# A change to a kernel

A Trainium2 kernel in raw Bass. Each change is traced through the code before it is run; then its result is given, and at the end why.

## The inputs

From the reference program:

~~~python
kernel_name = 'mk_xattn_ffn_d1_seqx_r2_9a55a3'
~~~

The reference program's inputs, by name, type and shape:

~~~text
x: float32 [2, 2048, 512]
ctx_1024: float32 [2, 77, 512]
L0_xattn_Wq: float32 [512, 512]
L0_xattn_bq: float32 [512]
L0_xattn_Wk: float32 [512, 512]
L0_xattn_bk: float32 [512]
L0_xattn_Wv: float32 [512, 512]
L0_xattn_bv: float32 [512]
L0_xattn_Wo: float32 [512, 512]
L0_xattn_bo: float32 [512]
L0_ffn_Wg: float32 [512, 2048]
L0_ffn_bg: float32 [2048]
L0_ffn_Wu: float32 [512, 2048]
L0_ffn_bu: float32 [2048]
L0_ffn_Wd: float32 [2048, 512]
L0_ffn_bd: float32 [512]
L0_ffn_Wq: float32 [512, 512]
L0_ffn_keys: float32 [4, 64, 2, 64]
L0_ffn_down_embed: float32 [2048, 512]
L0_ffn_up_embed: float32 [2048, 512]
~~~

## The kernel

This version passes the check below.

~~~python
import math
from contextlib import ExitStack
import concourse.bass as bass
from concourse import mybir
B, T, D = 2, 2048, 512
S, NH, E = 77, 16, 32
F = 2048
NEXP, H, NK, TOP = 2048, 4, 64, 8
P = 128
EPS = 1e-5
KD = D // P
FB = F // P
EB = NEXP // P
IB = P // NK
ST = 512
TT = ST // P
NST = B * T // ST
HG = P // E
SW = HG * S
NS = NH * S
NC = -(-NS // P)
PAIRS = [(c, g) for g in range(KD) for c in range((g * SW) // P, ((g + 1) * SW - 1) // P + 1)]
NV = len(PAIRS) * P
NX = NEXP // NK
RING = 3
ATT_PACE, RET_PACE = 1.0, 1.35
MIX = "MM" + 5 * "EEM" + 3 * "MME" + 3 * "ME"
LEAD = 8
SECOND = 4 * D
SLOT = SECOND + 2 * D
FAR = -3.0e38
class Engine:
    def __init__(self, engine, sem):
        self.engine, self.sem, self.count, self.seen = engine, sem, 0, {}
    def wait(self, *tokens):
        for t in tokens:
            if t is None:
                continue
            sem, value = t
            if self.seen.get(id(sem), 0) < value:
                self.seen[id(sem)] = value
                self.engine.wait_ge(sem, value)
    def do(self, make, *tokens):
        self.wait(*tokens)
        self.count += 1
        make(self.engine).then_inc(self.sem, 1)
        return (self.sem, self.count)
    def quiet(self, make, *tokens):
        self.wait(*tokens)
        make(self.engine)
    def last(self):
        return (self.sem, self.count) if self.count else None
class Dma:
    def __init__(self, sem):
        self.sem, self.count = sem, 0
    def start(self, eng, out, in_, *tokens):
        eng.wait(*tokens)
        self.count += 16
        eng.engine.dma_start(out, in_).then_inc(self.sem, 16)
        return (self.sem, self.count)
def program(nc, x, ctx_in, aWq, abq, aWk, abk, aWv, abv, aWo, abo,
            Wg, bg, Wu, bu, Wd, bd, rWq, rkeys, down, up, out):
    f32, f32r, bf16 = mybir.dt.float32, mybir.dt.float32r, mybir.dt.bfloat16
    ALU, ACT, AX = mybir.AluOpType, mybir.ActivationFunctionType, mybir.AxisListType
    stack = ExitStack()
    with stack:
        def sb(name, shape, dt=f32):
            return stack.enter_context(nc.sbuf_tensor(name, shape, dt))
        def sem(name):
            return stack.enter_context(nc.semaphore(name))
        PE, DVE = Engine(nc.tensor, sem("s_tensor")), Engine(nc.vector, sem("s_vector"))
        ACTE, POOL = Engine(nc.scalar, sem("s_scalar")), Engine(nc.gpsimd, sem("s_pool"))
        SP = Engine(nc.sync, None)
        def dma(name):
            return Dma(sem(name))
        bank = [stack.enter_context(nc.psum_tensor(f"bank{i}", [P, 512], f32)) for i in range(8)]
        bank_free = [[] for _ in range(8)]
        def f(ap):
            return ap.bitcast(f32)
        def take_bank(*banks):
            for b in banks:
                PE.wait(*bank_free[b])
                bank_free[b] = []
        def mm(o, l, r, first, final, loose=False):
            PE.quiet(lambda e: e.matmul(o, l, r, start=first, stop=final, skip_group_check=loose))
        def mm_end(o, l, r, first, final, *tokens, loose=False):
            return PE.do(lambda e: e.matmul(o, l, r, start=first, stop=final, skip_group_check=loose), *tokens)
        def three(o, lH, lL, rH, rL, first, final, loose=False):
            mm(o, lH, rH, first, False, loose=loose)
            mm(o, lH, rL, False, False, loose=loose)
            return mm_end(o, lL, rH, False, final, loose=loose)
        def flip(b, col, src, *tokens, rows=P, cols=P):
            return PE.do(lambda e: e.transpose(bank[b][0:cols, col:col + rows], src, ident[0:rows, 0:rows]),
                         *tokens)
        def part(src, high, low, *tokens, col=None):
            if col is None:
                th = ACTE.do(lambda e: e.activation(high, src, ACT.Copy), *tokens)
                tl = DVE.do(lambda e: e.tensor_tensor(low, src, f(high), ALU.subtract), th)
            else:
                th = ACTE.do(lambda e: e.activation(high, src, ACT.Identity, bias=col), *tokens)
                tl = DVE.do(lambda e: e.scalar_tensor_tensor(low, src, col, f(high), ALU.add, ALU.subtract), th)
            return th, tl
        kv_dram = nc.dram_tensor("kv_scratch", (B, P, 2 * NS + 2 * NV), f32).ap()
        wq_dram = nc.dram_tensor("wq_scratch", (KD, P, 2, KD, P), f32).ap()
        wo_dram = nc.dram_tensor("wo_scratch", (P, 2 * KD * D), f32).ap()
        w2_dram = nc.dram_tensor("w2_scratch", (P, 2 * KD * D), f32).ap()
        mlp_dram = nc.dram_tensor("mlp_scratch", (FB, P, SLOT), f32).ap()
        exp_dram = nc.dram_tensor("expert_scratch", (EB, P, 4 * D), f32).ap()
        x1_dram = nc.dram_tensor("x1_scratch", (2, P, TT, D), f32).ap()
        ident = sb("ident", [P, P])
        bias_col = sb("bias_col", [P, 2 * KD + 2 * FB])
        bo_row, bd_row = sb("bo_row", [P, D]), sb("bd_row", [P, D])
        iota = sb("iota", [P, NK, TOP], bf16)
        bound = sb("bound", [P, 1])
        t_id0 = POOL.do(lambda e: e.memset(ident[:, :], 0.0))
        t_id = POOL.do(lambda e: e.affine_select(out=ident[:, :], in_=ident[:, :], compare_op=ALU.not_equal,
                                                 fill=1.0, base=0, pattern=[[-1, P]], channel_multiplier=1), t_id0)
        POOL.do(lambda e: e.iota(iota[:, :, :], pattern=[[1, NK], [0, TOP]], base=0, channel_multiplier=0,
                                 allow_small_or_imprecise_dtypes=True))
        POOL.do(lambda e: e.memset(bound[:, :], (TOP - 0.5) * math.log(2.0)))
        xt = sb("xt", [P, TT, D])
        early = ExitStack()
        def tmp(name, shape, dt=f32):
            return early.enter_context(nc.sbuf_tensor(name, shape, dt))
        d_const, d_kv, d_image = dma("s_const"), dma("s_kv"), dma("s_image")
        d_pieces, d_ctx, d_keys = dma("s_pieces"), dma("s_ctx"), dma("s_keys")
        mats = {"k": aWk, "v": aWv, "q": aWq, "o": aWo, "2": rWq}
        wraw = {n: tmp(f"raw_{n}", [P, KD, D]) for n in mats}
        d_mat = {n: dma(f"s_raw_{n}") for n in mats}
        braw = tmp("braw", [P, P])
        bv_row = tmp("bv_row", [P, D])
        craw = tmp("craw", [P, B, D])
        t_c = d_ctx.start(SP, craw[0:S, :, :], ctx_in.rearrange("b s d -> s b d"))
        d_x = dma("s_x")
        x_v = x.rearrange("b (s t p) d -> (b s) p t d", t=TT, p=P)
        t_mat = {"k": d_mat["k"].start(SP, wraw["k"][:, :, :], aWk.rearrange("(k p) n -> p k n", p=P))}
        nb = 2 * KD + 2 * FB
        at = 0
        for src, n in ((abq, KD), (abk, KD), (bg, FB), (bu, FB)):
            d_const.start(SP, braw[at:at + n, :], src.rearrange("(n p) -> n p", p=P))
            at += n
        for dst, src in ((bo_row, abo), (bd_row, bd), (bv_row, abv)):
            t_b = d_const.start(SP, dst[:, :], src.unsqueeze(0).to_broadcast([P, D]))
        for n in ("v", "q", "o", "2"):
            t_mat[n] = d_mat[n].start(SP, wraw[n][:, :, :], mats[n].rearrange("(k p) n -> p k n", p=P))
        x_sent = {0: d_x.start(SP, xt[:, :, :], x_v[0])}
        kblk = tmp("kblk", [P, KD * P])
        keyT = tmp("keyT", [P, KD * P])
        rqT = tmp("rqT", [P, 2, KD * P])
        wkvT = tmp("wkvT", [P, 2, KD, D])
        cT = tmp("cT", [P, B, KD * S])
        vrow = tmp("vrow", [P, B, D])
        kbd = tmp("kbd", [P, NS])
        vexp = tmp("vexp", [P, NV])
        kbdH, kbdL = tmp("kbdH", [P, NS], f32r), tmp("kbdL", [P, NS], f32r)
        vexH, vexL = tmp("vexH", [P, NV], f32r), tmp("vexL", [P, NV], f32r)
        image = {n: (tmp(f"img{n}H", [P, KD, D], f32r), tmp(f"img{n}L", [P, KD, D], f32r)) for n in ("q", "o", "2")}
        t_kz = DVE.do(lambda e: e.memset(kblk[:, :], 0.0))
        t_f = flip(7, 0, braw[0:nb, :], t_b, t_id, rows=nb, cols=P)
        t_bias = DVE.do(lambda e: e.tensor_copy(bias_col[:, :], bank[7][:, 0:nb]), t_f)
        bank_free[7] = [t_bias]
        bq_c = [bias_col[:, k:k + 1] for k in range(KD)]
        bk_c = [bias_col[:, KD + k:KD + k + 1] for k in range(KD)]
        bg_c = [bias_col[:, 2 * KD + k:2 * KD + k + 1] for k in range(FB)]
        bu_c = [bias_col[:, 2 * KD + FB + k:2 * KD + FB + k + 1] for k in range(FB)]
        for q in range(KD):
            for r in range(2):
                p_, h = (2 * q + r) // H, (2 * q + r) % H
                t_kp = d_keys.start(SP, kblk[r * NK:(r + 1) * NK, q * P + r * NK:q * P + (r + 1) * NK],
                                    rkeys[h, :, p_, :], t_kz)
        for w, n in enumerate(("k", "v")):
            for k in range(KD):
                take_bank(k)
                for r in range(KD):
                    t_f = flip(k, r * P, wraw[n][:, r, k * P:(k + 1) * P], t_mat[n])
                if k % 2:
                    t_w = ACTE.do(lambda e: e.activation(wkvT[:, w, k, :], bank[k][:, :], ACT.Copy), t_f)
                else:
                    t_w = t_w0 = DVE.do(lambda e: e.tensor_copy(wkvT[:, w, k, :], bank[k][:, :]), t_f)
                bank_free[k] = [t_w]
            t_wT = [t_w, t_w0]
        for b_ in range(B):
            take_bank(4)
            for k in range(KD):
                t_f = flip(4, k * S, craw[0:S, b_, k * P:(k + 1) * P], t_c, rows=S, cols=P)
            t_cT = DVE.do(lambda e: e.tensor_copy(cT[:, b_, :], bank[4][:, 0:KD * S]), t_f)
            bank_free[4] = [t_cT]
            c3 = cT[:, b_, :].rearrange("p (k n) -> p k n", k=KD)
            take_bank(5)
            PE.wait(*t_wT)
            for k in range(KD):
                t_v = mm_end(bank[5][0:S, :], c3[:, k, :], wkvT[:, 1, k, :], k == 0, k == KD - 1, t_cT)
            t_v = DVE.do(lambda e: e.tensor_tensor(vrow[0:S, b_, :], bank[5][0:S, :], bv_row[0:S, :], ALU.add), t_v, t_b)
            bank_free[5] = [t_v]
            t_z = DVE.do(lambda e: e.memset(vexp[:, :], 0.0), ACTE.last())
            for h in range(NH):
                r = h * S
                while r < (h + 1) * S:
                    c = r // P
                    n = min((h + 1) * S, (c + 1) * P) - r
                    col = PAIRS.index((c, h // HG)) * P + (h % HG) * E
                    t_p = d_pieces.start(SP, vexp[r - c * P:r - c * P + n, col:col + E],
                                         vrow[r - h * S:r - h * S + n, b_, h * E:(h + 1) * E], t_v, t_z)
                    r += n
            t_k0 = DVE.do(lambda e: e.memset(kbd[:, :], 0.0), ACTE.last())
            for g in range(KD):
                b = 6 + g % 2
                take_bank(b)
                for k in range(KD):
                    t_k = mm_end(bank[b][:, 0:S], wkvT[:, 0, k, g * P:(g + 1) * P], c3[:, k, :], k == 0, k == KD - 1)
                for r in range(HG):
                    rows = slice(r * E, (r + 1) * E)
                    col = g * SW + r * S
                    t_kb = DVE.do(lambda e: e.tensor_scalar(
                        kbd[rows, col:col + S], bank[b][rows, 0:S], bk_c[g][rows, :], None, ALU.add), t_k, t_k0)
                bank_free[b] = [t_kb]
            t_saved = (d_kv.sem, d_kv.count) if b_ else None
            DVE.wait(t_saved)
            th, tl = part(kbd[:, :], kbdH[:, :], kbdL[:, :], t_kb, t_saved)
            o = 0
            for src in (kbdH, kbdL):
                d_kv.start(SP, kv_dram[b_, :, o:o + NS], f(src[:, :]), th, tl)
                o += NS
            th, tl = part(vexp[:, :], vexH[:, :], vexL[:, :], t_p)
            for src in (vexH, vexL):
                t_kv_saved = d_kv.start(SP, kv_dram[b_, :, o:o + NV], f(src[:, :]), th, tl)
                o += NV
        take_bank(4)
        for q in range(KD):
            t_f = flip(4, q * P, kblk[:, q * P:(q + 1) * P], t_kp)
        t_keyT = DVE.do(lambda e: e.tensor_copy(keyT[:, :], bank[4][:, :]), t_f)
        bank_free[4] = [t_keyT]
        for n in ("q", "o", "2"):
            imgH, imgL = image[n]
            for k in range(KD):
                b = k
                take_bank(b)
                if n != "2":
                    for r in range(KD):
                        t_f = flip(b, r * P, wraw[n][:, r, k * P:(k + 1) * P], t_mat[n])
                else:
                    bb = 4 + k % 2
                    take_bank(bb)
                    for q in range(KD):
                        t_f = flip(bb, q * P, wraw[n][:, k, q * P:(q + 1) * P], t_mat[n])
                    t_r = DVE.do(lambda e: e.tensor_copy(rqT[:, k % 2, :], bank[bb][:, :]), t_f)
                    bank_free[bb] = [t_r]
                    for q in range(KD):
                        c = slice(q * P, (q + 1) * P)
                        t_f = mm_end(bank[b][:, c], rqT[:, k % 2, c], keyT[:, c], True, True, t_r, t_keyT)
                th, tl = part(bank[b][:, :], imgH[:, k, :], imgL[:, k, :], t_f)
                bank_free[b] = [th, tl]
            for i, src in enumerate((imgH, imgL)):
                if n == "q":
                    for g in range(KD):
                        t_image = d_image.start(SP, wq_dram[g, :, i, :, :], f(src[:, :, g * P:(g + 1) * P]), th, tl)
                else:
                    dst = wo_dram if n == "o" else w2_dram
                    t_image = d_image.start(SP, dst[:, i * KD * D:(i + 1) * KD * D],
                                            f(src[:, :, :]).rearrange("p k n -> p (k n)"), th, tl)
        everyone = [PE.last(), DVE.last(), ACTE.last(), POOL.last(), t_image, t_kv_saved]
        for e in (PE, DVE, ACTE, POOL, SP):
            e.wait(*everyone)
        early.close()
        ROOM = [2 * KD * ST, 2 * KD * ST, 4 * ST]
        with ExitStack() as plain:
            z_plain0, z_plain1, narrow_plain = (
                plain.enter_context(nc.sbuf_tensor(f"plain{i}", [P, n], f32)) for i, n in enumerate(ROOM))
        z_plain = [z_plain0, z_plain1]
        z_room = [sb(f"zT{i}", [P, ROOM[i]], f32r) for i in range(2)]
        narrow = sb("narrow", [P, ROOM[2]], f32r)
        ring = [sb(f"ring{i}", [P, SLOT], f32r) for i in range(RING)]
        raw = [sb(f"raw{i}", [P, D]) for i in range(2)]
        keysH, keysL = sb("keysH", [P, NS], f32r), sb("keysL", [P, NS], f32r)
        valsH, valsL = sb("valsH", [P, NV], f32r), sb("valsL", [P, NV], f32r)
        zTs = [tuple(z[:, o:o + KD * ST].rearrange("p (k t) -> p k t", k=KD) for o in (0, KD * ST)) for z in z_room]
        wide = sb("wide", [P, 2 * KD * ST], f32r)
        qH = wide[:, 0:KD * ST].rearrange("p (k t) -> p k t", k=KD)
        qL = wide[:, KD * ST:2 * KD * ST].rearrange("p (k t) -> p k t", k=KD)
        turned = [(narrow[:, 2 * c * ST:(2 * c + 1) * ST], narrow[:, (2 * c + 1) * ST:(2 * c + 2) * ST]) for c in range(2)]
        sims = [narrow_plain[:, t * D:(t + 1) * D] for t in range(TT)]
        last_probs = sb("last_probs", [P, NS])
        zn = sb("zn", [P, D])
        result = [sb(f"result{i}", [P, D]) for i in range(2)] + raw
        gate = [sb(f"gate{i}", [P, ST]) for i in range(2)]
        hidH = [sb(f"hid{i}H", [P, ST], f32r) for i in range(2)]
        hidL = [sb(f"hid{i}L", [P, ST], f32r) for i in range(2)]
        dense = [sb(f"dense{i}", [P, TT * P]) for i in range(2)]
        kept = [sb(f"kept{i}", [P, TT * P], bf16) for i in range(1 + 2 * (H // 2))]
        spreadV, spreadG = sb("spreadV", [P, TT * P]), sb("spreadG", [P, TT * P])
        firsts = [sb(f"firsts{i}", [P, TT, H * NX]) for i in range(2)]
        seconds = [sb(f"seconds{i}", [P, TT, H * NK]) for i in range(2)]
        bounds = [sb(f"bounds{i}", [P, TT, H * NX], bf16) for i in range(2)]
        codes = [sb(f"codes{i}", [P, TT, H * NK * IB], bf16) for i in range(2)]
        clamps = sb("clamps", [P, 2, TT])
        stats = sb("stats", [P, 2, 6])
        mv = sb("mv", [P, TT, 2])
        std, rstd = sb("std", [P, TT]), sb("rstd", [P, TT])
        mx, den, rden = (sb(n, [P, NH]) for n in ("mx", "den", "rden"))
        HT, HC = H * TOP, H * TOP * TOP
        assert 2 * H * TOP * NX == H * TOP * NK
        top = sb("top", [P, 2 * HT])
        index = sb("index", [P, 2 * HT], mybir.dt.uint32)
        index_f = sb("index_f", [P, 2 * HT], bf16)
        cand = sb("cand", [P, HC])
        left = sb("left", [P, HC])
        weight = sb("weight", [P, HC])
        best, row, beyond, counted = (sb(n, [P, HT]) for n in ("best", "row", "beyond", "counted"))
        count = sb("count", [P, HT], bf16)
        total, inv = sb("total", [P, H]), sb("inv", [P, H])
        onehot = sb("onehot", [P, H * TOP * NX], bf16)
        NB = FB + EB
        MLP, EXPERT = 0, 1
        counters, mixed = {MLP: 0, EXPERT: 0}, []
        for letter in MIX:
            kind = MLP if letter == "M" else EXPERT
            mixed.append((kind, counters[kind]))
            counters[kind] += 1
        assert counters == {MLP: FB, EXPERT: EB}
        lead = [(MLP, j) for j in range(LEAD)]
        for j in range(EB):
            lead += [(EXPERT, j)] + ([(MLP, j + LEAD)] if j + LEAD < FB else [])
        order = lead + mixed * (NST - 1)
        d_ring = [dma(f"s_ring{i}") for i in range(RING)]
        d_second = [dma(f"s_second{i}") for i in range(RING)]
        d_save = [dma(f"s_save{i}") for i in range(RING)]
        d_raw = [dma(f"s_raw{i}") for i in range(2)]
        slot_ready, second_ready, slot_free, t_written, made = {}, {}, [None] * RING, {}, {}
        raw_free, raw_sent, raw_used = [[], []], [], [0]
        raw_order = []
        for kind, m in lead:
            cols = slice(m * P, (m + 1) * P)
            if kind == MLP:
                for W in (Wg, Wu):
                    raw_order.append([(lambda r: r[:, :].rearrange("p (k n) -> p k n", k=KD),
                                       W[:, cols].rearrange("(k p) n -> p k n", p=P))])
                raw_order.append([(lambda r: r[:, :], Wd[cols, :])])
            else:
                for W in (down, up):
                    raw_order.append([(lambda r, a=a: r[a:P:IB, :], W[m * P + a * NK:m * P + (a + 1) * NK, :])
                                      for a in range(IB)])
        def send_raw():
            n = len(raw_sent)
            if n < len(raw_order):
                for dst, src in raw_order[n]:
                    t_sent = d_raw[n % 2].start(SP, dst(raw[n % 2]), src, *raw_free[n % 2])
                raw_sent.append(t_sent)
        def make_slot(n):
            s = n % RING
            mlp, j = order[n][0] == MLP, order[n][1]
            firsts_ = 2 if mlp else 1
            tokens = []
            for c in range(firsts_ + 1):
                r = raw_used[0]
                raw_used[0] += 1
                high, low = (c * D, (firsts_ + c) * D) if c < firsts_ else (SECOND, SECOND + D)
                hi, lo = ring[s][:, high:high + D], ring[s][:, low:low + D]
                free = [slot_free[s], made.get(n - RING)]
                DVE.wait(*free)
                if not mlp and c == 0:
                    b = 5
                    take_bank(b)
                    for k in range(KD):
                        t_f = flip(b, k * P, raw[r % 2][:, k * P:(k + 1) * P], raw_sent[r])
                    th, tl = part(bank[b][:, :], hi, lo, t_f, *free)
                    bank_free[b] = [th, tl]
                    raw_free[r % 2] = [t_f]
                else:
                    src = raw[r % 2][:, :]
                    th = ACTE.do(lambda e: e.activation(hi, src, ACT.Copy), raw_sent[r], *free)
                    tl = POOL.do(lambda e: e.tensor_tensor(lo, src, f(hi), ALU.subtract), th, *free)
                    raw_free[r % 2] = [th, tl]
                tokens += [th, tl]
                send_raw()
                if c < firsts_:
                    yield
            slot_ready[n] = second_ready[n] = tokens
            dst = mlp_dram[j] if mlp else exp_dram[j]
            o = 2 * firsts_ * D
            d_save[s].start(SP, dst[:, 0:o], f(ring[s][:, 0:o]), *tokens)
            t_written[order[n]] = made[n] = d_save[s].start(SP, dst[:, o:o + 2 * D], f(ring[s][:, SECOND:SLOT]), *tokens)
        making = []
        def make_piece():
            if making and next(making[0], "done") == "done":
                making.pop(0)
        def fill_first(n, t_free):
            if NB <= n < NB * NST:
                s, (kind, j) = n % RING, order[n]
                src, o = (mlp_dram[j], 4 * D) if kind == MLP else (exp_dram[j], 2 * D)
                slot_ready[n] = [d_ring[s].start(SP, f(ring[s][:, 0:o]), src[:, 0:o],
                                                 t_free, t_written[order[n]], made.get(n - RING))]
        def fill_second(n):
            if n < NB:
                making.append(make_slot(n))
            elif n < NB * NST:
                s, (kind, j) = n % RING, order[n]
                src, o = (mlp_dram[j], 4 * D) if kind == MLP else (exp_dram[j], 2 * D)
                second_ready[n] = [d_second[s].start(SP, f(ring[s][:, SECOND:SLOT]), src[:, o:o + 2 * D],
                                                     slot_free[s], t_written[order[n]], made.get(n - RING))]
        out_v = out.rearrange("b (s t p) d -> (b s) p t d", t=TT, p=P)
        d_x1 = dma("s_x1")
        d_wq = [dma(f"s_wq{i}") for i in range(2)]
        d_wide = dma("s_wide")
        d_res = [dma(f"s_res{i}") for i in range(TT)]
        d_out = [dma(f"s_out{i}") for i in range(TT)]
        x1_saved, retrieved, spread_done = {}, {}, {}
        stats_used, zn_used = [[], []], [None, None]
        def statistics(t, *tokens):
            ts = DVE.do(lambda e: e.bn_stats(stats[:, t % 2, :], xt[:, t, :]), *tokens, *stats_used[t % 2])
            tm = DVE.do(lambda e: e.bn_aggr(mv[:, t, :], stats[:, t % 2, :]), ts, zn_used[0])
            stats_used[t % 2] = [tm]
            return tm
        def normalise(zT, tm, t_z, row, t_row):
            te = DVE.do(lambda e: e.tensor_scalar(std[:, :], mv[:, :, 1], EPS, None, ALU.add), tm, zn_used[0])
            tq = ACTE.do(lambda e: e.activation(std[:, :], std[:, :], ACT.Sqrt), te)
            yield
            t_std = DVE.do(lambda e: e.reciprocal(rstd[:, :], std[:, :]), tq)
            def centre(t):
                tz = zn_used[0] = DVE.do(lambda e: e.tensor_scalar(
                    zn[:, :], xt[:, t, :], mv[:, t, 0:1], rstd[:, t:t + 1], ALU.subtract, ALU.mult), t_std, zn_used[1])
                t_row.append(POOL.do(lambda e: e.tensor_tensor(xt[:, t, :], xt[:, t, :], row[:, :], ALU.add), tz))
                return tz
            tz = centre(0)
            yield
            for t in range(TT):
                b = 6 + t % 2
                take_bank(b)
                for k in range(KD):
                    zn_used[1] = flip(b, k * P, zn[:, k * P:(k + 1) * P], tz)
                t_f = zn_used[1]
                if t + 1 < TT:
                    tz = centre(t + 1)
                tok = slice(t * P, (t + 1) * P)
                src = bank[b][:, :].rearrange("p (k t) -> p k t", k=KD)
                th, tl = part(src, zT[0][:, :, tok], zT[1][:, :, tok], t_f)
                bank_free[b] = [th, tl]
                t_z.append([th, tl])
                yield
        def save_x1(i):
            x1_saved[i] = d_x1.start(SP, x1_dram[i % 2], xt[:, :, :], *attended[i][2])
        def send_x(i):
            x_sent[i] = d_x.start(SP, xt[:, :, :], x_v[i], x1_saved.get(i - 1), zn_used[0])
        def attention(i):
            zT = zTs[i % 2]
            t_x = x_sent.pop(i)
            if i % (NST // B) == 0:
                o = 0
                for dst, n in ((keysH, NS), (keysL, NS), (valsH, NV), (valsL, NV)):
                    d_kv.start(SP, f(dst[:, :]), kv_dram[i // (NST // B), :, o:o + n], PE.last())
                    o += n
            t_kv = (d_kv.sem, d_kv.count)
            def send_wq(g):
                c = (g % 2) * 2 * KD * P
                return d_wq[g % 2].start(SP, f(narrow[:, c:c + 2 * KD * P]),
                                         wq_dram[g].rearrange("p a k n -> p (a k n)"), PE.last(), sims_taken[0])
            t_wq = {g: send_wq(g) for g in range(2)}
            yield
            for t in range(TT):
                tm = statistics(t, t_x)
                if t % 2:
                    yield
            t_bo, t_z = [], []
            for _ in normalise(zT, tm, t_z, bo_row, t_bo):
                yield
            t_z = t_z[-1]
            for g in range(KD):
                b = 6 + g % 2
                take_bank(b)
                PE.wait(*t_z, t_wq[g])
                c = (g % 2) * 2 * KD * P
                for k in range(KD):
                    w = narrow[:, c + k * P:c + (k + 1) * P]
                    w_ = narrow[:, c + (KD + k) * P:c + (KD + k + 1) * P]
                    t_q = three(bank[b][:, :], w, w_, zT[0][:, k, :], zT[1][:, k, :], k == 0, k == KD - 1)
                th, tl = part(bank[b][:, :], qH[:, g, :], qL[:, g, :], t_q, col=bq_c[g])
                bank_free[b] = [th, tl]
                t_qs = [th, tl]
                if g + 2 < KD:
                    t_wq[g + 2] = send_wq(g + 2)
                yield
            probs = [z_plain[i % 2][:, t * NS:(t + 1) * NS] for t in range(TT - 1)] + [last_probs[:, :]]
            def scores(t, half):
                tok = slice(t * P, (t + 1) * P)
                for g in (2 * half, 2 * half + 1):
                    b = 6 + g % 2
                    take_bank(b)
                    PE.wait(*t_qs, t_kv)
                    c = slice(g * SW, (g + 1) * SW)
                    t_s = three(bank[b][:, 0:SW], qH[:, g, tok], qL[:, g, tok], keysH[:, c], keysL[:, c], True, True)
                    v = bank[b][:, 0:SW].rearrange("p (h s) -> p h s", h=HG)
                    hs = slice(g * HG, (g + 1) * HG)
                    t_m = DVE.do(lambda e: e.tensor_reduce(mx[:, hs], v, AX.X, ALU.max), t_s, mx_used[0])
                    mx_used[0] = t_d = DVE.do(lambda e: e.tensor_tensor(
                        probs[t][:, c].rearrange("p (h s) -> p h s", h=HG), v,
                        mx[:, hs].unsqueeze(2).to_broadcast([P, HG, S]), ALU.subtract), t_m)
                    bank_free[b] = [t_d]
                return t_d
            def weigh(t, t_d):
                p3 = probs[t].rearrange("p (h s) -> p h s", h=NH)
                yield
                t_e = ACTE.do(lambda e: e.activation(probs[t], probs[t], ACT.Exp, scale=E ** -0.5), t_d)
                yield
                t_n = DVE.do(lambda e: e.tensor_reduce(den[:, :], p3, AX.X, ALU.add), t_e, den_used[0])
                t_r = den_used[0] = DVE.do(lambda e: e.reciprocal(rden[:, :], den[:, :]), t_n, rden_used[0])
                rden_used[0] = (DVE if t == TT - 1 else POOL).do(lambda e: e.tensor_tensor(
                    p3, p3, rden[:, :].unsqueeze(2).to_broadcast([P, NH, S]), ALU.mult), t_r)
                t_probs.append(rden_used[0])
            t_probs, weighing = [], iter(())
            for t in range(TT):
                scores(t, 0)
                next(weighing, None)
                yield
                t_d = scores(t, 1)
                next(weighing, None)
                weighing = weigh(t, t_d)
                next(weighing)
                yield
            for _ in weighing:
                yield
            yield
            def turn(c):
                n = min(P, NS - c * P)
                take_bank(7)
                for t in range(TT):
                    t_f = flip(7, t * P, probs[t][:, c * P:c * P + n], t_probs[t], cols=n)
                hi, lo = turned[c % 2]
                th, tl = part(bank[7][0:n, :], hi[0:n, :], lo[0:n, :], t_f)
                bank_free[7] = [th, tl]
                return [th, tl]
            yield
            t_turned = {0: turn(0)}
            t_att = {}
            for m, (c, g) in enumerate(PAIRS):
                yield
                if c + 1 < NC and c + 1 not in t_turned:
                    t_turned[c + 1] = turn(c + 1)
                first, final = m == 0 or PAIRS[m - 1][1] != g, m + 1 == len(PAIRS) or PAIRS[m + 1][1] != g
                if first:
                    take_bank(6)
                PE.wait(*t_turned[c])
                n = min(P, NS - c * P)
                v = slice(m * P, (m + 1) * P)
                hi, lo = turned[c % 2]
                t_o = three(bank[6][:, :], valsH[0:n, v], valsL[0:n, v], hi[0:n, :], lo[0:n, :], first, final)
                if final:
                    t_att[g] = part(bank[6][:, :], qH[:, g, :], qL[:, g, :], t_o)
                    bank_free[6] = [*t_att[g]]
            wo = z_room[i % 2]
            t_w = d_wide.start(SP, f(wo[:, :]), wo_dram, PE.last())
            yield
            yield
            yield
            yield
            for t in range(TT):
                tok = slice(t * P, (t + 1) * P)
                b = 6 + t % 2
                take_bank(b)
                PE.wait(*t_att[KD - 1], t_w)
                for k in range(KD):
                    t_y = three(bank[b][:, :], qH[:, k, tok], qL[:, k, tok], wo[:, k * D:(k + 1) * D],
                                wo[:, (KD + k) * D:(KD + k + 1) * D], k == 0, k == KD - 1)
                t_x1 = DVE.do(lambda e: e.tensor_tensor(xt[:, t, :], bank[b][:, :], xt[:, t, :], ALU.add), t_y, t_bo[t])
                bank_free[b] = [t_x1]
                tm = statistics(t, t_x1)
                yield
            t_w = d_wide.start(SP, f(wide[:, :]), w2_dram, PE.last())
            t_z2, t_bd = [], []
            for _ in normalise(zT, tm, t_z2, bd_row, t_bd):
                yield
            t_sim = []
            for t in range(TT):
                tok = slice(t * P, (t + 1) * P)
                b = 6 + t % 2
                take_bank(b)
                PE.wait(*t_z2[t], t_w)
                for k in range(KD):
                    t_y = three(bank[b][:, :], zT[0][:, k, tok], zT[1][:, k, tok], wide[:, k * D:(k + 1) * D],
                                wide[:, (KD + k) * D:(KD + k + 1) * D], k == 0, k == KD - 1)
                t_c = ACTE.do(lambda e: e.activation(sims[t], bank[b][:, :], ACT.Copy), t_y)
                bank_free[b] = [t_c]
                t_sim.append(t_c)
                yield
            attended[i] = (t_sim, t_z2, t_bd)
        mx_used, den_used, rden_used = [None], [None], [None]
        attended, sims_taken = {}, [None]
        def retrieval(i, t):
            V = DVE.do
            i_ = i % 2
            first, second = firsts[i_][:, t, :], seconds[i_][:, t, :]
            code = codes[i_][:, t, :].rearrange("p (h j i) -> p h j i", h=H, i=IB)
            bound_i = bounds[i_][:, t, :]
            t_sim = attended[i][0][t]
            sim = sims[t].rearrange("p (g n) -> p g n", g=2 * H)
            top3 = top[:, :].rearrange("p (g n) -> p g n", g=2 * H)
            for half in range(2):
                gs = range(half * H, (half + 1) * H)
                for g in gs:
                    t1 = V(lambda e: e.max(top3[:, g, :], sim[:, g, :]), t_sim)
                for g in gs:
                    t1 = V(lambda e: e.max_index(index[:, g * TOP:(g + 1) * TOP], top3[:, g, :], sim[:, g, :]), t1)
                yield
            t1 = V(lambda e: e.tensor_copy(index_f[:, :], index[:, :]), t1)
            t5 = V(lambda e: e.tensor_tensor(
                first.rearrange("p (h n) -> p h n", h=H), sim[:, 0:H, 0:NX],
                top3[:, 0:H, 0:1].to_broadcast([P, H, NX]), ALU.subtract), t1, *spread_done.get(i - 2, []))
            t5 = V(lambda e: e.tensor_tensor(
                second.rearrange("p (h n) -> p h n", h=H), sim[:, H:2 * H, :],
                top3[:, H:2 * H, 0:1].to_broadcast([P, H, NK]), ALU.subtract), t5)
            c4 = cand[:, :].rearrange("p (h a b) -> p h a b", h=H, a=TOP)
            for h in range(H):
                t2 = V(lambda e: e.tensor_tensor(
                    c4[:, h, :, :], top3[:, h, :].unsqueeze(2).to_broadcast([P, TOP, TOP]),
                    top3[:, H + h, :].unsqueeze(1).to_broadcast([P, TOP, TOP]), ALU.add), t1)
            c2 = cand[:, :].rearrange("p (h n) -> p h n", h=H)
            l2 = left[:, :].rearrange("p (h n) -> p h n", h=H)
            b2 = best[:, :].rearrange("p (h n) -> p h n", h=H)
            for h in range(H):
                t3 = V(lambda e: e.max(b2[:, h, :], c2[:, h, :]), t2)
            yield
            for h in range(H):
                t3 = V(lambda e: e.match_replace(l2[:, h, :], b2[:, h, :], c2[:, h, :], FAR), t3)
            t4 = V(lambda e: e.tensor_tensor(weight[:, :].rearrange("p (h n) -> p h n", h=H), c2,
                                             b2[:, :, 0:1].to_broadcast([P, H, TOP * TOP]), ALU.subtract), t3)
            yield
            t4 = ACTE.do(lambda e: e.activation(weight[:, :], weight[:, :], ACT.Exp), t4)
            ta = ACTE.do(lambda e: e.activation(first, first, ACT.Exp), t5)
            tb = ACTE.do(lambda e: e.activation(second, second, ACT.Exp), t5)
            t3 = V(lambda e: e.tensor_tensor(left[:, :], left[:, :], cand[:, :], ALU.is_lt), t3)
            t_n = V(lambda e: e.tensor_reduce(counted[:, :], left[:, :].rearrange("p (r n) -> p r n", n=TOP), AX.X, ALU.add), t3)
            t_n = V(lambda e: e.tensor_copy(count[:, :], counted[:, :]), t_n)
            one = onehot[:, :].rearrange("p (h i r) -> p h i r", h=H, r=TOP)
            t9 = V(lambda e: e.tensor_tensor(
                one, iota[:, 0:NX, :].unsqueeze(1).to_broadcast([P, H, NX, TOP]),
                index_f[:, 0:HT].rearrange("p (h r) -> p h r", h=H).unsqueeze(2).to_broadcast([P, H, NX, TOP]),
                ALU.is_equal), t1)
            t9 = V(lambda e: e.tensor_tensor(
                one, one, count[:, :].rearrange("p (h r) -> p h r", h=H).unsqueeze(2).to_broadcast([P, H, NX, TOP]),
                ALU.mult), t9, t_n)
            yield
            for n in (4, 2):
                t9 = V(lambda e: e.tensor_tensor(one[:, :, :, 0:n], one[:, :, :, 0:n], one[:, :, :, n:2 * n], ALU.add), t9)
            t9 = V(lambda e: e.tensor_tensor(bound_i.rearrange("p (h i) -> p h i", h=H),
                                             one[:, :, :, 0], one[:, :, :, 1], ALU.add), t9)
            yield
            t_b = ACTE.do(lambda e: e.activation(bound_i, bound_i, ACT.Exp, bias=bound[:, :], scale=-math.log(2.0)), t9)
            t4 = V(lambda e: e.tensor_tensor(weight[:, :], weight[:, :], left[:, :], ALU.mult), t4, t3)
            t4 = V(lambda e: e.tensor_reduce(row[:, :], weight[:, :].rearrange("p (r n) -> p r n", n=TOP), AX.X, ALU.add), t4)
            t6 = V(lambda e: e.tensor_reduce(total[:, :], row[:, :].rearrange("p (h n) -> p h n", h=H), AX.X, ALU.add), t4)
            t6 = V(lambda e: e.reciprocal(inv[:, :], total[:, :]), t6)
            t8 = V(lambda e: e.tensor_tensor(first.rearrange("p (h n) -> p h n", h=H), first.rearrange("p (h n) -> p h n", h=H),
                                             inv[:, :].unsqueeze(2).to_broadcast([P, H, NX]), ALU.mult), ta, t6)
            t7 = V(lambda e: e.scalar_tensor_tensor(beyond[:, :], index_f[:, 0:HT], float(NX), row[:, :],
                                                    ALU.is_ge, ALU.mult), t6)
            b3 = beyond[:, :].rearrange("p (h n) -> p h n", h=H)
            t7 = V(lambda e: e.tensor_tensor(b3, b3, inv[:, :].unsqueeze(2).to_broadcast([P, H, TOP]), ALU.mult), t7)
            t7 = V(lambda e: e.tensor_reduce(clamps[:, i_, t:t + 1], beyond[:, :], AX.X, ALU.add), t7)
            yield
            one = onehot[:, :].rearrange("p (h j r) -> p h j r", h=H // 2, r=TOP)
            tc = t9
            for pair in range(2):
                hs = slice(pair * (H // 2), (pair + 1) * (H // 2))
                tc = V(lambda e: e.tensor_tensor(
                    one, iota[:, :, :].unsqueeze(1).to_broadcast([P, H // 2, NK, TOP]),
                    index_f[:, HT:2 * HT].rearrange("p (h r) -> p h r", h=H)[:, hs, :].unsqueeze(2).to_broadcast(
                        [P, H // 2, NK, TOP]), ALU.is_equal), tc)
                yield
                for n in (4, 2):
                    tc = V(lambda e: e.scalar_tensor_tensor(one[:, :, :, 0:n], one[:, :, :, 0:n], 2.0 ** n,
                                                            one[:, :, :, n:2 * n], ALU.mult, ALU.add), tc)
                yield
                for r in range(H // 2):
                    tc = V(lambda e: e.scalar_tensor_tensor(
                        code[:, pair * (H // 2) + r, :, :], one[:, r, :, 0:1].to_broadcast([P, NK, IB]), 2.0,
                        one[:, r, :, 1:2].to_broadcast([P, NK, IB]), ALU.mult, ALU.add), tc)
            sims_taken[0] = tc
            retrieved[i] = retrieved.get(i, []) + [tc, t8, t7, tb, t_b]
            yield
        dense_ready, dense_free = {}, [None, None]
        kept_free, v_used = [None] * len(kept), [None]
        def spread(i, eb):
            i_ = i % 2
            def shaped(a):
                return a[:, :].rearrange("p (t j i) -> p t j i", t=TT, i=IB)
            def by_first(a, h):
                o = h * NX + eb * IB
                return a[i_][:, :, o:o + IB].unsqueeze(2).to_broadcast([P, TT, NK, IB])
            def by_second(h):
                return seconds[i_][:, :, h * NK:(h + 1) * NK].unsqueeze(3).to_broadcast([P, TT, NK, IB])
            def slot(h):
                return 0 if h < H // 2 else 1 + (h - H // 2) * 2 + eb % 2
            def mask(h):
                code = codes[i_][:, :, h * NK * IB:(h + 1) * NK * IB].rearrange("p t (j i) -> p t j i", i=IB)
                return DVE.do(lambda e: e.tensor_tensor(shaped(kept[slot(h)]), code, by_first(bounds, h), ALU.is_gt),
                              *retrieved[i], kept_free[slot(h)])
            d4, v4, g4 = shaped(dense[eb % 2]), shaped(spreadV), shaped(spreadG)
            on_pool = range(H // 2, H)
            k_pool = [mask(h) for h in on_pool]
            kp = POOL.last()
            yield
            for h in range(H // 2):
                k = mask(h)
                k = DVE.do(lambda e: e.tensor_tensor(v4, shaped(kept[slot(h)]), by_first(firsts, h), ALU.mult), k, v_used[0])
                kept_free[slot(h)] = k
                yield
                if h == 0:
                    k0 = v_used[0] = DVE.do(lambda e: e.tensor_tensor(d4, v4, by_second(h), ALU.mult), k, dense_free[eb % 2])
                    if eb == EB - 1:
                        last = d4[:, :, NK - 1, IB - 1]
                        k0 = DVE.do(lambda e: e.tensor_tensor(last, last, clamps[:, i_, :], ALU.add), k0)
                    yield
                else:
                    k = DVE.do(lambda e: e.tensor_tensor(v4, v4, by_second(h), ALU.mult), k)
                    k0 = v_used[0] = DVE.do(lambda e: e.tensor_tensor(d4, d4, v4, ALU.add), k, k0)
                    yield
            for h, k in zip(on_pool, k_pool):
                kp = POOL.do(lambda e: e.tensor_tensor(g4, shaped(kept[slot(h)]), by_first(firsts, h), ALU.mult), k, kp)
                kept_free[slot(h)] = kp
                kp = POOL.do(lambda e: e.tensor_tensor(g4, g4, by_second(h), ALU.mult), kp)
                kp = POOL.do(lambda e: e.tensor_tensor(d4, d4, g4, ALU.add), kp, k0)
            dense_ready[i, eb] = kp
            if eb == EB - 1:
                spread_done[i] = [kp, DVE.last()]
        def all_weights():
            for i in range(NST):
                for eb in range(EB):
                    while experts_done[0] < i * EB + eb - 1 or len(retrieved.get(i, [])) < 5 * TT:
                        yield
                    for _ in spread(i, eb):
                        yield
        def background():
            for t in range(TT):
                for _ in retrieval(0, t):
                    yield 0.5
            for i in range(1, NST):
                for _ in attention(i):
                    yield ATT_PACE if i > 1 else 0.85
                for t in range(TT):
                    for _ in retrieval(i, t):
                        yield RET_PACE if i > 1 else 0.9
                    if t == 0:
                        save_x1(i)
                    if t == 1 and i + 1 < NST:
                        send_x(i + 1)
                while current[0] < i:
                    yield 1.0
        for n in range(RING):
            fill_second(n)
        for n, _ in enumerate(attention(0)):
            if n in (0, 1):
                send_raw()
            elif n % 3 == 0:
                make_piece()
        save_x1(0)
        send_x(1)
        def project(i, n, m, ready):
            nb_ = n % NB
            if nb_ == 0:
                take_bank(*range(TT))
            PE.wait(*ready, *second_ready.pop(n))
            wH, wL = (ring[n % RING][:, o:o + D] for o in (SECOND, SECOND + D))
            for t in range(TT):
                tok = slice(t * P, (t + 1) * P)
                k = three(bank[t][:, :], hidH[m][:, tok], hidL[m][:, tok], wH, wL, nb_ == 0, nb_ == NB - 1)
            slot_free[n % RING] = k
            fill_second(n + RING)
            if nb_ == NB - 1:
                finish(i, k)
        def send_back(i):
            for t in range(TT):
                t_back[t] = d_res[t].start(SP, result[t][:, :], x1_dram[i % 2, :, t, :], x1_saved[i],
                                           (d_out[t].sem, d_out[t].count), *(raw_free[t - 2] if t >= 2 else ()))
        def finish(i, k):
            for t in range(TT):
                r = result[t]
                t_r = DVE.do(lambda e: e.tensor_tensor(r[:, :], bank[t][:, :], r[:, :], ALU.add), k, t_back[t])
                bank_free[t] = [t_r]
                d_out[t].start(SP, out_v[i][:, t, :], r[:, :], t_r)
        t_back = [None] * TT
        experts_done, current, spent = [0], [0], [0.0]
        weights, beside = all_weights(), background()
        def aside(n):
            make_piece()
            for _ in range(2 if n < NB else 1):
                next(weights, None)
            spent[0] -= 1.0
            while spent[0] < 0.0:
                spent[0] += next(beside, 1.0)
        later = None
        for n in range(NST * NB):
            i, nb_ = n // NB, n % NB
            kind, j = order[n]
            m = n % 2
            zT = zTs[i % 2]
            w = ring[n % RING]
            if nb_ == 0:
                current[0] = i
                while i not in attended:
                    next(beside)
                PE.wait(*(tok for z in attended[i][1] for tok in z))
            if nb_ == NB - 1:
                send_back(i)
            while n not in slot_ready:
                make_piece()
            take_bank(4)
            PE.wait(*slot_ready.pop(n))
            low = (2 if kind == MLP else 1) * D
            for k in range(KD):
                c = k * P
                t_g0 = three(bank[4][:, :], w[:, c:c + P], w[:, low + c:low + c + P],
                             zT[0][:, k, :], zT[1][:, k, :], k == 0, k == KD - 1)
            if kind == MLP:
                t_s = ACTE.do(lambda e: e.activation(gate[m][:, :], bank[4][:, :], ACT.Silu, bias=bg_c[j]), t_g0)
                aside(n)
                take_bank(5)
                for k in range(KD):
                    c = D + k * P
                    t_g = three(bank[5][:, :], w[:, c:c + P], w[:, low + c:low + c + P],
                                zT[0][:, k, :], zT[1][:, k, :], k == 0, k == KD - 1)
                fill_first(n + RING, t_g)
                t_h = DVE.do(lambda e: e.scalar_tensor_tensor(gate[m][:, :], bank[5][:, :], bu_c[j], gate[m][:, :],
                                                              ALU.add, ALU.mult), t_g, t_s)
            else:
                t_s = ACTE.do(lambda e: e.activation(gate[m][:, :], bank[4][:, :], ACT.Silu), t_g0)
                fill_first(n + RING, t_g0)
                aside(n)
                while (i, j) not in dense_ready:
                    next(weights)
                take_bank(5)
                for t in range(TT):
                    t_g = flip(5, t * P, dense[j % 2][:, t * P:(t + 1) * P], dense_ready[i, j])
                dense_free[j % 2] = t_g
                experts_done[0] += 1
                t_h = DVE.do(lambda e: e.tensor_tensor(gate[m][:, :], bank[5][:, :], gate[m][:, :], ALU.mult), t_g, t_s)
            bank_free[4], bank_free[5] = [t_s], [t_h]
            t_hi = ACTE.do(lambda e: e.activation(hidH[m][:, :], gate[m][:, :], ACT.Copy), t_h)
            aside(n)
            t_lo = DVE.do(lambda e: e.tensor_tensor(hidL[m][:, :], gate[m][:, :], f(hidH[m][:, :]), ALU.subtract), t_hi)
            ready = (t_hi, t_lo)
            if later:
                project(*later)
            aside(n)
            later = (i, n, m, ready)
            aside(n)
        project(*later)
        for d in (*d_out, *d_save, d_kv, d_image, d_x1):
            SP.wait((d.sem, d.count))
_INS = ["x", "ctx_1024", "L0_xattn_Wq", "L0_xattn_bq", "L0_xattn_Wk", "L0_xattn_bk", "L0_xattn_Wv", "L0_xattn_bv",
        "L0_xattn_Wo", "L0_xattn_bo", "L0_ffn_Wg", "L0_ffn_bg", "L0_ffn_Wu", "L0_ffn_bu", "L0_ffn_Wd", "L0_ffn_bd",
        "L0_ffn_Wq", "L0_ffn_keys", "L0_ffn_down_embed", "L0_ffn_up_embed"]
def kernel(**inputs):
    import numpy as np
    import concourse.bacc as bacc
    from concourse.bass_utils import run_bass_kernel_spmd
    nc = bacc.Bacc("TRN2", target_bir_lowering=False, num_devices=1)
    arrays, args = {}, []
    for name in _INS:
        a = np.ascontiguousarray(inputs[name])
        arrays[f"in_{name}"] = a
        args.append(nc.dram_tensor(f"in_{name}", a.shape, mybir.dt.from_np(a.dtype), kind="ExternalInput").ap())
    args.append(nc.dram_tensor("out_0", (B, T, D), mybir.dt.float32, kind="ExternalOutput").ap())
    program(nc, *args)
    r = run_bass_kernel_spmd(nc, [arrays], core_ids=[0])
    return r.results[0]["out_0"]
~~~

## The check

Each version is built for the chip and then run in the instruction-level simulator with its race detector on. The run must end, and the outputs must be finite and agree with the reference within bounds. A version can fail by a data race, a semaphore race, a deadlock, NaN or inf, wrong values, a read of memory that it has not written, or a refusal by the build. The simulator fills memory that was never written with NaN and refuses most reads of bytes that still belong to an earlier tile.

## Change 1, to the kernel above

~~~diff
--- before.py
+++ after.py
@@ -259,8 +259,9 @@
                     t_image = d_image.start(SP, dst[:, i * KD * D:(i + 1) * KD * D],
                                             f(src[:, :, :]).rearrange("p k n -> p (k n)"), th, tl)
         everyone = [PE.last(), DVE.last(), ACTE.last(), POOL.last(), t_image, t_kv_saved]
-        for e in (PE, DVE, ACTE, POOL, SP):
-            e.wait(*everyone)
+        for e in (PE, DVE, ACTE, POOL):
+            e.wait(*everyone[:4])
+        SP.wait(*everyone)
         early.close()
         ROOM = [2 * KD * ST, 2 * KD * ST, 4 * ST]
         with ExitStack() as plain:
@@ -748,7 +749,7 @@
         for n, _ in enumerate(attention(0)):
             if n in (0, 1):
                 send_raw()
-            elif n % 3 == 0:
+            elif n > 12 and n % 3 == 0:
                 make_piece()
         save_x1(0)
         send_x(1)
~~~

### Trace

1. The hunks.
 - Hunk 1: PE, DVE, ACTE and POOL now wait on `everyone[:4]`, which are the four compute tokens. Only SP still waits on `t_image` and `t_kv_saved` (semaphores `s_image`, `s_kv`). This touches the reuse of the `early` SBUF region.
 - Hunk 2: in the loop over `attention(0)`, `make_piece()` first runs at n = 15 instead of n = 3. This touches `ring`, `raw` and banks 5 and 4.

2. What the two dropped tokens covered. `d_image.start(SP, ...)` reads `imgqH/L`, `imgoH/L` and `img2H/L`. `d_kv.start(SP, kv_dram...)` reads `kbdH/L` and `vexH/L`. The compute tokens prove that those tiles were written; they say nothing of the image DMAs' reads or of the second batch's kv DMAs' reads. The Trainium skill's DMA page says that the ordering available is the completion semaphore, waited in full. So the question is which compute engine writes the old bytes with no link to SP's wait.

3. Early layout, in bytes per partition from the end of `xt`:
 - five `raw_*` 0–40960, `braw` to 41472, `bv_row` to 43520, `craw` to 47616;
 - `kblk` to 49664, `keyT` to 51712, `rqT` to 55808, `wkvT` to 72192;
 - `cT` (616 floats) to 74656, `vrow` to 78752, `kbd` (1232 floats) to 83680.
 `PAIRS` has 3+3+4+3 = 13 entries, so NV = 1664 and `vexp` ends at 90336. `kbdH/L` end at 100192 and `vexH/L` at 113504. `imgqH` is 113504–121696, `imgqL` 121696–129888, and the o and 2 images run to 162656.

4. Late layout from the same start, with the stacked contexts released by `early.close()`:
 - `zT0` 0–16384, `zT1` to 32768, `narrow` to 40960;
 - three rings of 12288 to 77824, `raw` to 81920, keys to 91776, vals to 105088;
 - `wide` to 121472, `last_probs` to 126400, `zn` 126400–128448.
 `result` through `firsts` follow to 162240, and `seconds` to 170432. `stats`, `mv`, `std` and `rstd` lie above 180000, clear of the old tiles. `zn` lies wholly inside old `imgqL`, with more than 1 KiB on either side.

5. Do ring writes close? The first slot's ACT copy waits `raw_sent[r]`, and that DMA is issued by SP after `SP.wait(*everyone)`. POOL's subtraction waits `th`. These writes stay ordered behind both dropped tokens. The later start leaves enough pieces: the main loop has `while n not in slot_ready: make_piece()`. Hunk 2 closes by itself.

6. Do the loaded tiles close? Keys, vals, `narrow` and `wide` are written by SP DMAs after its wait, or by engines downstream of `t_wq`. The query projection has `PE.wait(*t_z, t_wq[g])`, and the `qH/qL` writes follow its matmul. `zT0` is written before that by `part` in `normalise`, but it covers only the old `raw_k` and `raw_v`, whose last readers are PE flips covered by `everyone[:4]`. These close.

7. Does `zn` close? In `attention(0)` the path is `statistics(t, t_x)`, then `te`, `tq`, `t_std`, then `centre(0)`, which writes `zn[:, :]` on DVE with waits `t_std, zn_used[1]`; the latter is None on the first trip.
 - `t_x` is `x_sent[0]`, a DMA issued on SP near the start of the program, before any image DMA. It implies nothing about `s_image`.
 - `te` and `t_std` are DVE, `tq` is ACT, and ACT's waits are compute tokens only.
 - `centre(1)` to `centre(3)` add a PE flip token, and those flips wait only on `tz` and `bank_free[6/7]`, again compute tokens.
 No chain reaches SP's wait, and `t_wq` is first waited after `normalise` ends.

8. Could the q image DMA be ordered some other way? It is issued at `wq_dram[g, :, i, :, :]` with tokens `th, tl`. Its completion on `s_image` would end the read, and no compute engine waits on that semaphore. Later o and 2 image work uses other tiles and does not wait for it. In practice the q copy may well be finished when `zn` is written, but that is timing and not an order. Even in the old schedule of pieces, the n = 3 piece would come after `tq`, and `centre(0)` precedes n = 4, so DVE would not have inherited the order either.

9. Weighing. The failing pair is SP's DMA read of `imgqL` (126400–128448) against DVE's write of `zn` in `centre`, unordered on every schedule. No deadlock arises from hunk 1, since it only removes waits and no increments. Wrong contents in `wq_dram` are possible only if the DMA is late. The forecast is a data race reported at the first `zn` write; the remaining doubt is whether the detector counts accesses that are unordered but far apart in time.

Verdict before the run: it fails with a data race (chance of passing: 10 in 100).

### Result

The version failed with a data race.

~~~text
RaceCondition: Single-core race (core 0)
WRITE(zn) without proper synchronization with prior op READ(imgqL) that updates s_image to 80, but this WRITE only waited on s_image >= 0. The prior op is SDMA packets on HWDGE queue of SP (qSPDynamicHW) engines 0,1,2,3,4,5,6,7,8,9,10,11,12,13,14,15 (#84 on engine 0).
Prior Instruction I-386 :  SP DMACopy out=[dt.float32@wq_scratch_set+512:[[1024, 128], [128, 4], [1, 128]]] in=[dt.float32@imgqL_set:[[2048, 128], [512, 4], [1, 128]]] queue=qSPDynamicHW mode=Copy oob_is_err=True cce_op=AluOpType.bypass single_packet=False ant_dge_precooked=True  update:S[s_image]+=16
Current Instruction I-551 : DVE TensorScalarPtr wait:S[s_vector]>=77 out=[dt.float32@zn_set:[[512, 128], [1, 512]]] in=[dt.float32@xt_set:[[2048, 128], [1, 512]], dt.float32@mv_set:[[8, 128], [1, 1]], dt.float32@rstd_set:[[4, 128], [1, 1]]] op0=AluOpType.subtract reverse0=False op1=AluOpType.mult reverse1=False apply_transpose=False is_tensor_scalar_addr=False is_scalar_tensor_tensor=False is_tensor_tensor_scan=False negate_second_output=False  update:S[s_vector]++1
~~~

## Trying a fix

Trace step 7 found this fault: I-551, the DVE write of `zn` in `centre(0)`, has no wait on `s_image`, while I-386 still reads `imgqL` until its increment to 80. The repair can give that first write `t_image`; the initially empty `zn_used[1]` is a place for it.

~~~diff
--- before.py
+++ after.py
@@ -406,5 +406,5 @@
         d_out = [dma(f"s_out{i}") for i in range(TT)]
         x1_saved, retrieved, spread_done = {}, {}, {}
-        stats_used, zn_used = [[], []], [None, None]
+        stats_used, zn_used = [[], []], [None, t_image]
         def statistics(t, *tokens):
             ts = DVE.do(lambda e: e.bn_stats(stats[:, t % 2, :], xt[:, t, :]), *tokens, *stats_used[t % 2])
~~~

`centre(0)` now waits for all twelve image DMAs, a count of 192, before the first write of `zn`, which lies wholly inside old `imgqL`. SP issues those DMAs earlier, so no cycle arises. Other compute writes over old DMA sources, in `wide` and `last_probs`, follow PE's wait on `t_wq`, whose DMA SP issues after both tokens. The remaining risk is a detector that does not carry that order. Chance of passing: 91 in 100.

The patched version passed the check.

The run confirms that the patched version passes the check; it was not run on a chip. The patch cures the fault: `centre(0)` waits before it overwrites `imgqL`. The four low q copies are the ones that read those bytes, but all twelve share one semaphore, so the full 192 is the sound count. DVE and what follows `tz` give up overlap with the rest. Hunk 2 stays; no run tested it alone.

## Why change 1 failed

The rule is the Trainium skill's DMA page's: a DMA's completion semaphore, at its full increment, is the ordering available. Before the change all five engines waited for `t_image` and `t_kv_saved` ahead of `early.close()`, so every later write on them was ordered behind the reads.

A chip could be harmed: a late DMA would save `zn` values as query weights. No chip run shows it.

The trace in hindsight. Step 7, resting on the layout in steps 3 and 4, decided it; the message names that pair. All byte sums recount correctly.

Step 1 is wrong on the banks: `make_slot` takes only bank 5, and only for an expert slot, while the three slots queued for `attention(0)` are all MLP, so hunk 2 touches no bank. Step 7 has one false phrase: "ACT's waits are compute tokens only". ACT earlier waits for `t_p` (`s_pieces`) and, for the second batch, `t_saved` (`s_kv` at 64). Neither covers `s_image`, so the finding stands.

Step 6 leaves out `last_probs` (121472–126400), which also overlaps `imgqL`; its writes follow `t_qs`, hence `t_wq`, and close. It also leaves out the tiles of step 4 from `result` to the start of `seconds`, which lie over the rest of `imgqL` and the o and 2 images. Their compute writes follow PE's wait on `t_wq` too, and their DMA writes are issued by SP after its wait, so they close as well; the patch's own argument names only `wide` and `last_probs`. The patched version's pass agrees with that: one added token at `zn` was enough.

The failing run settles step 9's doubt for this pair: the detector reported it as unordered, though the message gives no times. Step 8's claim that the old piece schedule would not have helped is right by the code, not run.

To carry over. When a barrier before tile reuse is narrowed, map old tiles onto new ones and, for each DMA that may still read or write an old tile, follow the waits of every new write over those bytes, on each engine, back to that DMA's completion semaphore; the wait may be the writer's own or one that it inherits through another engine.
